# A change to a kernel

A Trainium2 kernel in raw Bass. Each change is traced through the code before it is run; then its result is given, and at the end why.

## The inputs

From the reference program:

~~~python
kernel_name = 'mk_conv_preact_d2_conv_nchw128_r4_5c31e9'
~~~

The reference program's inputs, by name, type and shape:

~~~text
x: float32 [4, 32, 64, 64]
L0_conv_conv_a_w: float32 [16, 32, 3, 3]
L0_conv_conv_a_b: float32 [16]
L0_conv_conv_b_w: float32 [16, 32, 3, 3]
L0_conv_conv_b_b: float32 [16]
L0_conv_bn_a_gamma: float32 [16]
L0_conv_bn_a_beta: float32 [16]
L0_conv_bn_a_mean: float32 [16]
L0_conv_bn_a_var: float32 [16]
L0_conv_bn_b_gamma: float32 [16]
L0_conv_bn_b_beta: float32 [16]
L0_conv_bn_b_mean: float32 [16]
L0_conv_bn_b_var: float32 [16]
L0_conv_att_a_w: float32 [1, 18, 1, 1]
L0_conv_att_a_b: float32 [1]
L0_conv_att_b_w: float32 [1, 18, 1, 1]
L0_conv_att_b_b: float32 [1]
L0_conv_att_bn_a_gamma: float32 [1]
L0_conv_att_bn_a_beta: float32 [1]
L0_conv_att_bn_a_mean: float32 [1]
L0_conv_att_bn_a_var: float32 [1]
L0_conv_att_bn_b_gamma: float32 [1]
L0_conv_att_bn_b_beta: float32 [1]
L0_conv_att_bn_b_mean: float32 [1]
L0_conv_att_bn_b_var: float32 [1]
L0_conv_attn_a_w: float32 [1, 4, 3, 3]
L0_conv_attn_b_w: float32 [1, 4, 3, 3]
L0_conv_scale1: float32 []
L0_conv_scale2: float32 []
L1_conv_offset_w: float32 [18, 32, 3, 3]
L1_conv_offset_b: float32 [18]
L1_conv_mod_w: float32 [9, 32, 3, 3]
L1_conv_mod_b: float32 [9]
L1_conv_weight: float32 [32, 32, 3, 3]
L1_conv_bias: float32 [32]
L1_conv_gamma: float32 [32]
L1_conv_beta: float32 [32]
~~~

## The kernel

This version passes the check below. Parts that the changes do not touch are left out, as marked.

~~~python
import concourse.bass as bass
from concourse import mybir
from contextlib import ExitStack
import numpy as np
B, C, H, W = 4, 32, 64, 64
NPIX = H * W
KK = 9
BR = C // 2
P128 = B * C
PAD_T = 2
XR, XC = H + 6, W + 2
AR = H + 2
CH_ROWS = 8
NCH = H // CH_ROWS
HH = H // 2
NQ = HH // CH_ROWS
NT = B * HH
NOFF = 27
NCOL = B * NOFF
ATT_ROWS = KK * B * 2
POS_ROWS = KK * 4
MAP_ROWS = ATT_ROWS + POS_ROWS
IMLEN = H * AR
NPART = 3
NXP = NPART * B
SELK = NXP * 2 + 2
KW = KK * C
G3 = 3 * C
GW = KK * G3
ZLEAD = 6
ZSLOTS = HH + ZLEAD
MAP_PARTS = ((0, 4, 5), (4, 6, 7), (6, 8, 8))
BR_EPS, ATT_EPS, GN_EPS, BN_EPS = 1e-3, 1e-5, 1e-5, 1e-5
BANK = 512
CREDIT = 4
V_CB, V_GAMMA, V_BETA, V_MEAN, V_VAR, V_ATTW, V_SCALE, V_DBIAS, V_DGAMMA, V_DBETA = range(10)
A_WGH, A_WGW, A_B, A_GAMMA, A_BETA, A_MEAN, A_VAR = range(7)
def conv_deform_kernel(nc, d, out):
    f32 = mybir.dt.float32
    bf16 = mybir.dt.bfloat16
    ALU = mybir.AluOpType
    ACT = mybir.ActivationFunctionType
    AX = mybir.AxisListType
    ds = bass.ds
    ctx = ExitStack()
    with ctx:
        def sb(name, shape, dt=f32):
            return ctx.enter_context(nc.sbuf_tensor(name, shape, dt))
        def sem(name):
            return ctx.enter_context(nc.semaphore(name))
        x_sb = sb("x_sb", [P128, NPIX])
        xpad = sb("xpad", [P128, XR, XC])
        woff = sb("woff", [P128, KK, NCOL])
        wz = sb("wz", [P128, B, KW])
        vec = sb("vec", [P128, 10])
        attp = sb("attp", [MAP_ROWS, 7, 2])
        attt = sb("attt", [MAP_ROWS, 2, 2])
        rowm = sb("rowm", [MAP_ROWS, 5])
        attm = sb("attm", [P128, B * 2])
        attw = sb("attw", [P128, B * 2])
        offb = sb("offb", [P128, NCOL])
        rbias = sb("rbias", [P128, 3])
        warm = sb("warm", [P128, 6])
        bstats = sb("bstats", [P128, 2 * NCH, 6])
        avg4 = sb("avg4", [P128, P128])
        identf = sb("identf", [P128, P128])
        identh = sb("identh", [P128, P128], bf16)
        sel = sb("sel", [SELK, B + 1, P128], bf16)
        small = sb("small", [P128, 64])
        stats = sb("stats", [P128, NCH, 6])
        offs = sb("offs", [P128, HH, NCOL])
        hy = sb("hy", [P128, 3, HH * B * KK])
        stage = sb("stage", [P128, 4, 3, 2 * W])
        dist = sb("dist", [P128, 2, KK * W])
        hx = sb("hx", [P128, 2, KK, 2 * W])
        prod = sb("prod", [P128, 2, GW])
        reach = sb("reach", [P128, HH * B])
        reach_c = sb("reach_c", [P128, 2])
        reach_i = sb("reach_i", [1, NT], mybir.dt.int32)
# ... lines 80 to 84 left out
        far_u = sb("far_u", [P128, KK])
        far_s = sb("far_s", [P128, C])
        zreg = sb("zreg", [P128, ZSLOTS, KW])
        preg = sb("preg", [P128, KK * HH * W], bf16)
        areg = sb("areg", [P128, NPIX])
        wreg = sb("wreg", [P128, NPIX // 2])
        w0 = wreg[:, 0:KK * P128].rearrange("p (k m) -> p k m", k=KK)
        blkm = wreg[0:MAP_ROWS, KK * P128:(KK + 2) * P128].rearrange("p (s m) -> p s m", s=2)
        mapw = wreg[0:MAP_ROWS, (KK + 2) * P128:(KK + 3) * P128]
        tpart = wreg[:, :].bitcast(bf16)
        far_x = wreg[:, 0:3 * P128].rearrange("p (k m) -> p k m", k=3)
        far_z = wreg[:, 3 * P128:3 * P128 + KW]
        far_p = wreg[:, 3 * P128 + KW:3 * P128 + 2 * KW]
        z_sb = zreg
        zflat = zreg[:, :, :].rearrange("p a n -> p (a n)")
        attpad = zflat[0:B * 2, 0:AR * AR]
        im2col = zflat[0:MAP_ROWS, AR * AR:AR * AR + IMLEN]
        out_t = zflat[:, 0:NPIX]
        f_sb = preg[:, 0:2 * NPIX].bitcast(f32)
        px = preg[0:SELK, :].rearrange("p (k n) -> p k n", k=KK)
        acc = areg[:, :].rearrange("p (y b o) -> p y b o", y=HH, b=B)
        parts = areg[:, NPIX // 2:NPIX // 2 + HH * NPART * B * KK // 2].bitcast(bf16)\
            .rearrange("p (y k q b) -> p y k q b", y=HH, k=KK, q=NPART)
        sig = dist[:, :, 0:BANK]
        hyt = prod[:, :, :].rearrange("p a n -> p (a n)")[:, 0:HH * B * KK]
        ps = ctx.enter_context(nc.psum_tensor("ps", [P128, 8 * BANK], f32))
        x_loaded = [sem(f"x_loaded{i}") for i in range(4)]
        w0_zeroed = sem("w0_zeroed")
        zeroed = sem("zeroed")
        w0_loaded = sem("w0_loaded")
        params_loaded = sem("params_loaded")
        map_loaded = sem("map_loaded")
        late_loaded = sem("late_loaded")
        vchain = sem("vchain")
        st_ready = sem("st_ready")
        pool_turns = sem("pool_turns")
        warmed = sem("warmed")
        warm_in = sem("warm_in")
        root_in = sem("root_in")
        root_done = sem("root_done")
        x1_ready = sem("x1_ready")
        rbias_ready = sem("rbias_ready")
        xpad_zeroed = sem("xpad_zeroed")
# ... lines 128 to 141 left out
        norm2 = sem("norm2")
# ... lines 143 to 146 left out
        off_ready = sem("off_ready")
# ... lines 148 to 150 left out
        tp_saved = sem("tp_saved")
        px_ready = sem("px_ready")
        mod_ready = sem("mod_ready")
        hya_ready = sem("hya_ready")
        hy_ready = sem("hy_ready")
        quarter_link = sem("quarter_link")
        zrow_staged = sem("zrow_staged")
        zrow_made = sem("zrow_made")
        zrow_saved = sem("zrow_saved")
        dist_made = sem("dist_made")
        dist_ready = sem("dist_ready")
        g_ready = sem("g_ready")
        g_used = sem("g_used")
# ... lines 164 to 188 left out
        oy_v, ox_v, mod_v = (offv[:, :, :, j, :] for j in range(3))
        def per_tile(ap):
            return ap.rearrange("p (y b k) -> p y b k", y=HH, b=B)
        dist_ps = ps[:, 0:KK * W]
        TAPS = (range(0, BANK // G3), range(BANK // G3, KK))
        def g_ps(u, h):
            at = (2 + 2 * u + h) * BANK
            return ps[:, at:at + len(TAPS[h]) * G3].rearrange("p (k r o) -> p k r o", r=3, o=C)
        tp_ps = ps[0:NPART * B * KK, 4 * BANK:5 * BANK].bitcast(bf16)
        far_ps = ps[:, 2 * BANK:2 * BANK + KW]
        def z_ps(u):
            return ps[:, (6 + u) * BANK:(6 + u) * BANK + KW]
        def pair(row):
            return xpad[:, ds(row, 2, step=HH), :]
        def col(i, n=P128):
            return small[0:n, i:i + 1]
        MV, RSTD, BS, BB, MV2, RSTD2, MVB, SQ, MEANB, DB, VARB, SC, SH, T0, T1 = \
            0, 2, 3, 4, 5, 7, 8, 10, 11, 12, 13, 14, 15, 16, 17
        ROOT_IN, ROOT_OUT, ROOT_TMP = 40, 44, 48
        PX_DMAS = 2 * KK
        NLATE = 2 * B + 5
        NORM1 = NCH // 2
        block = ctx.enter_context(nc.Block())
        FAR = H + 2
        FAR1 = 128
        def far_rows(eng, tile, turn):
            tiles, turns, code = (eng.alloc_register(n) for n in ("far_tiles", "far_turn", "far_code"))
            eng.reg_mov(tiles, 0)
# ... lines 217 to 232 left out
        def _(sync):
            for q in range(4):
                n = NPIX // 4
                sync.dma_start(x_sb[:, q * n:(q + 1) * n], d["x"][:, q * n:(q + 1) * n])\
                    .then_inc(x_loaded[q], 16)
            sync.wait_ge(w0_zeroed, 1)
            for b in range(B):
                s = slice(b * C, (b + 1) * C)
                sync.dma_start(w0[s, :, s], d["w0"]).then_inc(w0_loaded, 16)
            sync.dma_start(im2col[ATT_ROWS:MAP_ROWS, :], d["pos"]).then_inc(pos_loaded, 16)
            sync.wait_ge(zeroed, 2)
            for b in range(B):
                s = slice(b * C, (b + 1) * C)
                sync.dma_start(woff[s, :, b * NOFF:(b + 1) * NOFF], d["woff"]).then_inc(late_loaded, 16)
                sync.dma_start(wz[s, b, :], d["wz"]).then_inc(late_loaded, 16)
            sync.dma_start(offb[:, :], d["offb"]).then_inc(late_loaded, 16)
            sync.dma_start(avg4[:, :], d["avg4"]).then_inc(late_loaded, 16)
            sync.dma_start(identf[:, :], d["identf"]).then_inc(late_loaded, 16)
            sync.dma_start(identh[:, :], d["identh"].bitcast(bf16)).then_inc(late_loaded, 16)
            sync.dma_start(sel[:, :, :], d["sel"].bitcast(bf16)).then_inc(late_loaded, 16)
            for i, (c0, c1, saved) in enumerate(MAP_PARTS):
                sync.wait_ge(att_saved, saved + CREDIT)
                n0, n1 = c0 * CH_ROWS * AR, min(c1 * CH_ROWS * AR, IMLEN - 2)
                for t in range(KK):
                    o = (t // 3) * AR + t % 3
                    sync.dma_start(im2col[t * B * 2:(t + 1) * B * 2, n0:n1],
                                   attpad[:, o + n0:o + n1]).then_inc(im2col_ready[i], 16)
            sync.wait_ge(sig_used, NCH + CREDIT)
            sync.dma_start(px[SELK - 2:SELK, :, :], d["prow"].bitcast(bf16)).then_inc(px_ready, 16)
            n = CH_ROWS * W
            for q in range(NQ):
                sync.wait_ge(px_ready, 16 * (1 + q * PX_DMAS))
                sync.wait_ge(tp_saved, q + 1 + CREDIT)
                for g in range(2):
                    for k in range(KK):
                        sync.dma_start(px[g * NXP:(g + 1) * NXP, k, q * n:(q + 1) * n],
                                       tpart[k * NXP:(k + 1) * NXP,
                                             g * HH * W + q * n:g * HH * W + (q + 1) * n])\
                            .then_inc(px_ready, 16)
            for c in range(NCH):
                sync.wait_ge(res_ready, c + 1)
                sync.dma_start(out[:, c * BANK:(c + 1) * BANK], x_sb[:, c * BANK:(c + 1) * BANK])\
                    .then_inc(stored, 16)
            sync.wait_ge(stored, 16 * NCH)
        @block.gpsimd
        def _(pool):
            pool.memset(w0[:, :, :], 0.0).then_inc(w0_zeroed, 1)
            pool.memset(xpad[:, :, :], 0.0).then_inc(xpad_zeroed, 1)
            pool.memset(woff[:, :, :], 0.0).then_inc(zeroed, 1)
            pool.memset(wz[:, :, :], 0.0).then_inc(zeroed, 1)
            pool.memset(attpad, 0.0).then_inc(attpad_zeroed, 1)
            pool.memset(hx[:, :, :, :], 0.0).then_inc(hx_zeroed, 1)
            def stage_row(slot, row):
                for dx in range(3):
                    pool.tensor_copy(stage[:, slot, dx, :].rearrange("p (g x) -> p g x", g=2),
                                     pair(row)[:, :, dx:dx + W]).then_inc(row_staged, 1)
            pool.wait_ge(norm2, 2)
            for row in (2, 3, 4):
                pool.wait_ge(off_ready, row - 2 + CREDIT)
                stage_row(row % 4, row + PAD_T)
            pool.wait_ge(norm2, 4)
            with pool.Fori(1, HH // 4) as iy:
                y = iy * 4
                for u in range(4):
                    pool.wait_ge(off_ready, y + (u - 1 + CREDIT))
                    pool.sem_inc(pool_turns, 1)
                    stage_row((u + 1) % 4, y + (u + 1 + PAD_T))
            def stage_z(n, u, row):
                pool.wait_ge(zrow_made, n + (CREDIT - 1))
                pool.sem_inc(pool_turns, 1)
                pool.tensor_copy(stage[:, u, 0, :].rearrange("p (g x) -> p g x", g=2),
                                 pair(row)[:, :, 1:1 + W]).then_inc(zrow_staged, 1)
            pool.wait_ge(off_ready, HH + CREDIT)
            with pool.Fori(0, B) as b:
                with pool.Fori(0, ZSLOTS // 2) as iy:
                    for u in range(2):
                        stage_z(b * ZSLOTS + iy * 2 + u, u, iy * 2 + u)
            far_row = pool.alloc_register("far_row")
            def far_stage(b, y, row, sign, n):
                pool.wait_ge(far_zmade, n + CREDIT)
                pool.sem_inc(pool_turns, 1)
                for ky in range(3):
                    for g in range(2):
                        at = y + (g * HH + ky - 1 + PAD_T) + (row if sign > 0 else row * -1)
                        pool.reg_alu(far_row, at + FAR, FAR + PAD_T - 1, ALU.max)
                        pool.reg_alu(far_row, far_row, FAR + PAD_T + H, ALU.min)
                        pool.reg_alu(far_row, far_row, FAR, ALU.subtract)
                        r = pool.snap(far_row, min_val=PAD_T - 1, max_val=PAD_T + H)
                        pool.tensor_copy(far_x[:, ky, g * W:(g + 1) * W],
                                         xpad[:, ds(r, 1), 1:1 + W].rearrange("p a x -> p (a x)"))\
                            .then_inc(far_staged, 1)
            pool.wait_ge(reach_ready, 2)
            pool.wait_ge(px_ready, 16 * (1 + NQ * PX_DMAS))
            far_rows(pool, lambda b, y, n: None, far_stage)
        @block.tensor
        def _(pe):
            pe.wait_ge(norm1, 1)
            pe.wait_ge(w0_loaded, 16 * B)
            def conv_chunk(c, u):
                for t in range(KK):
                    rows = xpad[:, ds(c * CH_ROWS + (PAD_T - 1 + t // 3), CH_ROWS), t % 3:t % 3 + W]
                    mm = pe.matmul(ps[:, u * BANK:(u + 1) * BANK], w0[:, t, :], rows,
                                   start=t == 0, stop=t == KK - 1)
                mm.then_inc(conv_ready, 1)
            def att_chunk(c, u):
                pe.wait_ge(f_ready, c + (1 + CREDIT))
                pe.wait_ge(att_saved, c + (CREDIT - 1))
                pe.matmul(ps[0:B * 2, (2 + u) * BANK:(3 + u) * BANK], attw[:, :],
                          f_sb[:, ds(c * BANK, BANK)], start=True, stop=True).then_inc(att_ready, 1)
            def map_chunk(c, u):
                pe.wait_ge(sig_ready, c + (CREDIT - 1))
                rows = im2col[:, ds(c * (CH_ROWS * AR), CH_ROWS * AR)]\
                    .rearrange("p (r x) -> p r x", x=AR)[:, :, 0:W]
                pe.matmul(ps[:, (4 + u) * BANK:(5 + u) * BANK], mapw[:, :], rows,
                          start=True, stop=True).then_inc(map_ready, 1)
            conv_chunk(0, 0)
            pe.wait_ge(attw_ready, 1)
# ... lines 350 to 363 left out
            pe.wait_ge(norm1, NORM1)
            pe.wait_ge(f_ready, NCH - 2 + CREDIT)
            conv_chunk(NCH - 1, 1)
            att_chunk(NCH - 1, 1)
# ... lines 368 to 372 left out
            def conv_quarter(q):
                for u in range(CH_ROWS):
                    rows = q * (3 * CH_ROWS) + u * 3
                    if not (isinstance(rows, int) and rows == 0):
                        pe.wait_ge(row_staged, rows)
                    pe.wait_ge(off_saved, q * CH_ROWS + (u - 4 + CREDIT + 1))
                    for t in range(KK):
                        mm = pe.matmul(ps[:, (u % 4) * BANK:(u % 4) * BANK + NCOL],
                                       stage[:, (u + t // 3 - 1) % 4, t % 3, :],
                                       woff[:, t, :], start=t == 0, stop=t == KK - 1)
                    mm.then_inc(off_ready, 1)
            def parts_quarter(q):
                pe.wait_ge(parts_ready, q + 1)
                pe.wait_ge(tp_saved, q + CREDIT)
                for i in range(CH_ROWS):
                    mm = pe.transpose(tp_ps[:, i * P128:(i + 1) * P128],
                                      parts[:, ds(q * CH_ROWS + i, 1), :, :, :]
                                      .rearrange("p y k q b -> p (y k q b)"), identh[:, :])
                mm.then_inc(tp_ready, 1)
            pe.wait_ge(first_staged, 9)
            conv_quarter(0)
            with pe.Fori(1, NQ) as q:
                conv_quarter(q)
                parts_quarter(q - 1)
            pe.wait_ge(reach_in, NQ)
            pe.transpose(ps[:, 6 * BANK:6 * BANK + P128], reach[:, :], identf[:, :]).then_inc(reach_t, 1)
            parts_quarter(NQ - 1)
            pe.wait_ge(reach_col, 1)
            pe.matmul(ps[0:1, 7 * BANK:7 * BANK + P128], reach_c[:, 1:2], identf[:, :],
                      start=True, stop=True).then_inc(reach_row, 1)
            pe.wait_ge(reach_read, 1)
            def px_wait(y):
                pe.wait_ge(px_ready, (y // CH_ROWS) * (16 * PX_DMAS) + 16 * (1 + PX_DMAS))
            def distance(b, y):
                w = sel[:, ds(b, 1), :].rearrange("p a n -> p (a n)")
                first = BANK // W
                for k0, k1 in ((first, KK), (0, first)):
                    mm = pe.matmul(dist_ps[:, k0 * W:k1 * W], w, px[:, k0:k1, ds(y * W, W)],
                                   start=True, stop=True)
                mm.then_inc(dist_made, 1)
            def z_row(b, n, u):
                pe.wait_ge(zrow_staged, n + 1)
                pe.wait_ge(zrow_saved, n + (CREDIT - 1))
                pe.matmul(z_ps(u), stage[:, u, 0, :], wz[:, ds(b, 1), :],
                          start=True, stop=True).then_inc(zrow_made, 1)
            px_wait(0)
            distance(0, 0)
            pe.wait_ge(dist_ready, 1)
            distance(0, 1)
            with pe.Fori(0, B) as b:
                for j in range(ZLEAD):
                    z_row(b, b * ZSLOTS + j, j % 2)
                with pe.Fori(0, HH // 2) as iy:
                    y = iy * 2
                    for u in range(2):
                        pe.wait_ge(dist_ready, b * HH + y + (u + 2))
                        px_wait((y + (u + 2)) % HH)
                        distance(b + (y + (u + 2)) // HH, (y + (u + 2)) % HH)
                        z_row(b, b * ZSLOTS + y + (ZLEAD + u), u)
                        pe.wait_ge(hx_ready, b * (2 * HH) + y * 2 + (2 * u + 2))
                        pe.wait_ge(g_used, b * HH + y + (u - 1 + CREDIT))
                        pe.wait_ge(zrow_saved, b * ZSLOTS + y + (u + 5 + CREDIT))
                        for h in range(2):
                            for i, k in enumerate(TAPS[h]):
                                mm = pe.matmul(g_ps(u, h)[:, i, :, :], hx[:, u, k, :],
                                               z_sb[:, ds(y + (u + k // 3), 3), k * C:(k + 1) * C],
                                               start=True, stop=True)
                        mm.then_inc(g_ready, 1)
            def far_tile(b, y, n):
                pe.wait_ge(dist_ready, n + (NT + 2))
                distance(b, y)
            def far_turn(b, y, row, sign, n):
                pe.wait_ge(far_staged, n * 6 + 6)
                for ky in range(3):
                    s = slice(ky * 3 * C, (ky + 1) * 3 * C)
                    mm = pe.matmul(z_ps(0)[:, s], far_x[:, ky, :],
                                   wz[:, ds(b, 1), s], start=True, stop=True)
                mm.then_inc(far_zmade, 1)
                pe.wait_ge(far_zsaved, n + 1)
                pe.wait_ge(far_used, n + CREDIT)
                for k in range(KK):
                    mm = pe.matmul(far_ps[:, k * C:(k + 1) * C], hx[:, 0, k, :],
                                   far_z[:, k * C:(k + 1) * C], start=True, stop=True)
                mm.then_inc(far_made, 1)
            pe.wait_ge(acc_ready, NT)
            pe.wait_ge(px_ready, 16 * (1 + NQ * PX_DMAS))
            far_rows(pe, far_tile, far_turn)
            pe.wait_ge(acc_final, 1)
            pe.wait_ge(dist_ready, NT + 2)
            for c in range(NCH):
                if c >= 2:
                    pe.wait_ge(outt_saved, c - 1)
                for i in range(4):
                    mm = pe.transpose(ps[:, (c % 2) * BANK + i * P128:(c % 2) * BANK + (i + 1) * P128],
                                      acc[:, 4 * c + i, :, :].rearrange("p b o -> p (b o)"), identf[:, :])
                mm.then_inc(outt_made, 1)
            pe.wait_ge(bst_ready, 1)
            pe.matmul(ps[:, 2 * BANK:2 * BANK + 1], avg4[:, :], col(MVB), start=True, stop=True)\
# ... lines 471 to 475 left out
        def _(act):
# ... lines 477 to 485 left out
            def root(i, n=P128, w=1):
                act.wait_ge(root_in, i + 1)
                act.activation(small[0:n, ROOT_OUT:ROOT_OUT + w], small[0:n, ROOT_IN:ROOT_IN + w],
                               ACT.Sqrt).then_inc(root_done, 1)
# ... lines 490 to 494 left out
            def save_branches(c, u):
                act.wait_ge(conv_ready, c + 1)
                act.activation(f_sb[:, ds(c * BANK, BANK)], ps[:, u * BANK:(u + 1) * BANK],
                               ACT.Identity, bias=col(BB), scale=col(BS)).then_inc(f_ready, 1)
            def sigmoid_map(c, u):
                act.wait_ge(map_ready, c + 1)
                act.wait_ge(sig_used, c + (CREDIT - 1))
                act.activation(sig[:, u, :], ps[:, (4 + u) * BANK:(5 + u) * BANK], ACT.Sigmoid)\
                    .then_inc(sig_ready, 1)
# ... lines 504 to 516 left out
            with act.Fori(0, NQ) as q:
                rows = ds(q * CH_ROWS, CH_ROWS)
                act.wait_ge(off_saved, q * CH_ROWS + (CH_ROWS + CREDIT))
                act.activation(mod_v[:, rows], mod_v[:, rows], ACT.Sigmoid).then_inc(mod_ready, 1)
                for r in range(3):
                    act.activation(per_tile(hy[:, r, :])[:, rows], oy_v[:, rows], ACT.Abs,
# ... lines 523 to 527 left out
            def distance(t, u):
                act.wait_ge(dist_made, t + 1)
                act.activation(dist[:, u, :], dist_ps, ACT.Abs).then_inc(dist_ready, 1)
            def weights(t, u):
                act.wait_ge(dist_ready, t + 1)
                act.wait_ge(g_ready, t + (CREDIT - 1))
                for g in range(2):
                    s = slice(g * W, (g + 1) * W)
                    act.activation(hx[s, u, :, s], dist[s, u, :].rearrange("p (k x) -> p k x", k=KK),
                                   ACT.Relu, bias=rbias[s, 0:1], scale=-1.0).then_inc(hx_ready, 1)
            def save_z(n, slot, u):
                act.wait_ge(zrow_made, n + (1 + CREDIT))
                act.activation(z_sb[:, ds(slot, 1), :], z_ps(u), ACT.Copy).then_inc(zrow_saved, 1)
            act.wait_ge(hx_zeroed, 1)
            distance(0, 0)
            weights(0, 0)
            distance(1, 1)
            with act.Fori(0, B) as b:
                for j in range(ZLEAD):
                    save_z(b * ZSLOTS + j, j, j % 2)
                with act.Fori(0, HH // 2) as iy:
                    y = iy * 2
# ... lines 550 to 553 left out
            def far_tile(b, y, n):
                act.wait_ge(dist_made, n + (NT + 3))
                act.activation(dist[:, 0, :], dist_ps, ACT.Abs).then_inc(dist_ready, 1)
                act.wait_ge(dist_ready, n + (NT + 3))
                for g in range(2):
                    s = slice(g * W, (g + 1) * W)
                    act.activation(hx[s, 0, :, s], dist[s, 0, :].rearrange("p (k x) -> p k x", k=KK),
                                   ACT.Relu, bias=rbias[s, 0:1], scale=-1.0).then_inc(hx_ready, 1)
            def far_turn(b, y, row, sign, n):
                act.wait_ge(far_zmade, n + (1 + CREDIT))
                act.activation(far_z[:, :], z_ps(0), ACT.Copy).then_inc(far_zsaved, 1)
            act.wait_ge(reach_ready, 2)
            far_rows(act, far_tile, far_turn)
# ... lines 567 to 580 left out
        def _(vector):
            links = 0
            roots = 0
            def chain(ins):
                nonlocal links
                links += 1
                ins.then_inc(vchain, 1)
                vector.wait_ge(vchain, links)
            def rstd(dst, var, eps):
                nonlocal roots
                n, w = dst.shape
                v, r, t = (small[0:n, i:i + w] for i in (ROOT_IN, ROOT_OUT, ROOT_TMP))
                vector.tensor_scalar(v, var, eps, None, ALU.add).then_inc(root_in, 1)
                roots += 1
                vector.wait_ge(root_done, roots)
                chain(vector.reciprocal(dst, r))
                chain(vector.tensor_tensor(t, dst, dst, ALU.mult))
                chain(vector.scalar_tensor_tensor(t, t, -0.5, v, ALU.mult, ALU.mult))
                chain(vector.scalar_tensor_tensor(dst, t, 1.5, dst, ALU.add, ALU.mult))
# ... lines 600 to 605 left out
            for c in range(NCH):
                if c % 2 == 0:
                    vector.wait_ge(x_loaded[c // 2], 16)
                vector.bn_stats(stats[:, c, :], x_sb[:, c * BANK:(c + 1) * BANK]).then_inc(st_ready, 1)
            vector.wait_ge(st_ready, NCH)
            chain(vector.bn_aggr(small[:, MV:MV + 2], stats[:, :, :]))
            rstd(col(RSTD), col(MV + 1), GN_EPS)
# ... lines 613 to 616 left out
            for r0, r1 in zip(ends[:-1], ends[1:]):
                vector.tensor_scalar(inner[:, r0:r1, :], x3[:, r0:r1, :], col(MV), col(RSTD),
                                     ALU.subtract, ALU.mult).then_inc(norm1, 1)
            vector.wait_ge(params_loaded, 32)
            p_ = lambda i: vec[:, i:i + 1]
# ... lines 622 to 629 left out
            R = MAP_ROWS
# ... lines 631 to 633 left out
            M_ATT, M_GH, M_GW, M_PR, M_ONE = (rowm[:, i:i + 1] for i in range(5))
# ... lines 635 to 644 left out
            chain(vector.scalar_tensor_tensor(t1, attt[:, 1, :], M_GW, t1, ALU.mult, ALU.add))
            chain(vector.scalar_tensor_tensor(t1, attt[:, 1, :], M_PR, t1, ALU.mult, ALU.add))
            chain(vector.tensor_tensor(u_, u_, t1, ALU.add))
            chain(vector.tensor_scalar(mapw[:, :], blkm[:, 0, :], small[0:R, 23:24], None, ALU.mult))
            vector.scalar_tensor_tensor(mapw[:, :], blkm[:, 1, :], small[0:R, 24:25], mapw[:, :],
                                        ALU.mult, ALU.add).then_inc(mapw_ready, 1)
            vector.wait_ge(attpad_zeroed, 1)
            att3 = attpad.rearrange("p (r x) -> p r x", x=AR)
            def save_att(c, u):
                vector.wait_ge(att_ready, c + 1)
                vector.tensor_copy(att3[:, ds(c * CH_ROWS + 1, CH_ROWS), 1:1 + W],
                                   ps[0:B * 2, (2 + u) * BANK:(3 + u) * BANK]
                                   .rearrange("p (r x) -> p r x", x=W)).then_inc(att_saved, 1)
# ... lines 658 to 677 left out
            for c in range(MAP_PARTS[0][1], NCH, 2):
                add_branches(c)
            vector.wait_ge(st_ready, 2 * NCH)
            chain(vector.bn_aggr(small[:, MV2:MV2 + 2], stats[:, :, :]))
            rstd(col(RSTD2), col(MV2 + 1), GN_EPS)
            pieces2 = ((0, CH_ROWS), (HH - 1, HH + CH_ROWS), (CH_ROWS, HH - 1), (HH + CH_ROWS, H))
            for i, (r0, r1) in enumerate(pieces2):
                vector.tensor_scalar(inner[:, r0:r1, :], x3[:, r0:r1, :], col(MV2),
                                     col(RSTD2), ALU.subtract, ALU.mult).then_inc(norm2, 1)
                if i == 1:
                    vector.wait_ge(norm2, 2)
                    for slot, row in ((3, PAD_T - 1), (0, PAD_T), (1, PAD_T + 1)):
                        for dx in range(3):
                            vector.tensor_copy(stage[:, slot, dx, :].rearrange("p (g x) -> p g x", g=2),
                                               pair(row)[:, :, dx:dx + W]).then_inc(first_staged, 1)
            vector.wait_ge(late_loaded, 16 * NLATE)
            links_q = 6
            def link(ins, q, n):
                ins.then_inc(quarter_link, 1)
                vector.wait_ge(quarter_link, q * links_q + (n + 1))
            def offsets(q):
                y = q * CH_ROWS
                for u in range(CH_ROWS):
                    vector.wait_ge(off_ready, y + (u + 1 + CREDIT))
                    vector.tensor_tensor(offs[:, ds(y + u, 1), :],
                                         ps[:, (u % 4) * BANK:(u % 4) * BANK + NCOL],
                                         offb[:, :], ALU.add).then_inc(off_saved, 1)
                vector.wait_ge(off_saved, y + (CH_ROWS + CREDIT))
                rows = ds(y, CH_ROWS)
                vector.tensor_reduce(reach[:, :].rearrange("p (y b) -> p y b", b=B)[:, rows],
                                     oy_v[:, rows], AX.X, ALU.max,
                                     apply_absolute_value=True).then_inc(reach_in, 1)
                rest = hyt[:, 0:CH_ROWS * B * KK].rearrange("p (y b k) -> p y b k", y=CH_ROWS, b=B)
                part = [parts[:, rows, :, i, :].rearrange("p y k b -> p y b k") for i in range(NPART)]
                link(vector.tensor_copy(part[0], ox_v[:, rows]), q, 0)
                link(vector.tensor_tensor(rest, ox_v[:, rows], part[0], ALU.subtract), q, 1)
                link(vector.tensor_copy(part[1], rest), q, 2)
                vector.tensor_tensor(part[2], rest, part[1], ALU.subtract).then_inc(parts_ready, 1)
            def vertical_weights(q):
                rows = ds(q * CH_ROWS, CH_ROWS)
                vector.wait_ge(mod_ready, q + 1)
                for r in range(3):
                    hyr = per_tile(hy[:, r, :])[:, rows]
                    vector.wait_ge(hya_ready, q * 3 + (r + 1))
                    link(vector.tensor_scalar(hyr, hyr, -1.0, 0.0, ALU.add, ALU.min), q, 3 + r)
                    vector.scalar_tensor_tensor(hyr, hyr, -2.0, mod_v[:, rows], ALU.mult, ALU.mult)\
                        .then_inc(hy_ready, 1)
            with vector.Fori(0, NQ - 1) as q:
                offsets(q)
                vertical_weights(q)
            offsets(NQ - 1)
            vector.wait_ge(reach_t, 1)
            chain(vector.tensor_reduce(reach_c[:, 0:1], ps[:, 6 * BANK:6 * BANK + P128], AX.X, ALU.max))
            chain(vector.tensor_scalar(reach_c[:, 1:2], reach_c[:, 0:1], float(FAR - 1), None, ALU.min))
# ... lines 732 to 748 left out
            vector.tensor_copy(next_far[:, :], far_code[:, 1, 0:NT + 1]).then_inc(reach_ready, 2)
            vector.wait_ge(hy_ready, NQ * 3)
            with vector.Fori(0, B) as b:
                with vector.Fori(0, HH // 2) as iy:
# ... lines 753 to 767 left out
            def far_tile(b, y, n):
                vector.memset(far_r[:, :], 1.0).then_inc(far_turns, 1)
            def far_turn(b, y, row, sign, n):
                oy = offs[:, ds(y, 1), ds(b * NOFF, KK)].rearrange("p a k -> p (a k)")
                mod = offs[:, ds(y, 1), ds(b * NOFF + 2 * KK, KK)].rearrange("p a k -> p (a k)")
# ... lines 773 to 803 left out
            for c in range(NCH):
                vector.wait_ge(outt_saved, c + 1)
                for g in range(2):
                    vector.bn_stats(bstats[:, 2 * c + g, :],
                                    ot[:, g, 4 * c:4 * c + 4, :].rearrange("p y x -> p (y x)"))\
                        .then_inc(st_ready, 1)
            vector.wait_ge(st_ready, 4 * NCH)
            chain(vector.bn_aggr(small[:, MVB:MVB + 2], bstats[:, :, :]))
            vector.tensor_copy(col(62), col(MVB)).then_inc(bst_ready, 1)
# ... lines 813 to 820 left out
            chain(vector.tensor_tensor(col(T0), col(MEANB), col(SC), ALU.mult))
            vector.tensor_tensor(col(SH), p_(V_DBETA), col(T0), ALU.subtract).then_inc(bnc_ready, 1)
            for c in range(NCH):
                s = slice(c * BANK, (c + 1) * BANK)
# ... lines 825 to 827 left out
def _lay_out(i):
# ... lines 829 to 832 left out
    def bf(v):
        return (np.ascontiguousarray(v, f).view(np.uint32) >> 16).astype(np.uint16)
# ... lines 835 to 843 left out
    d["vec"] = np.tile(np.stack(cols, 1), (B, 1))
    ow, ob = L1("offset_w"), L1("offset_b")
    d["woff"] = taps(np.concatenate([ow[0::2], ow[1::2], L1("mod_w")])).transpose(1, 2, 0)
    d["offb"] = np.tile(np.concatenate([ob[0::2], ob[1::2], L1("mod_b")]), (P128, B))
    d["wz"] = taps(L1("weight")).transpose(1, 2, 0).reshape(C, KW)
# ... lines 849 to 851 left out
    d["attp"] = np.tile(np.array(per, f).T[None], (MAP_ROWS, 1, 1))
    tap = np.concatenate([np.repeat(np.arange(KK), B * 2), np.repeat(np.arange(KK), 4)])
    chan = np.concatenate([np.zeros(ATT_ROWS, int), np.tile([1, 2, 3, 0], KK)])
    attn = np.stack([taps(L0("attn_a_w"))[0], taps(L0("attn_b_w"))[0]])
    d["attt"] = np.stack([attn[:, 0, tap], attn[:, chan, tap]]).transpose(2, 0, 1)
    kind = np.concatenate([np.zeros(ATT_ROWS, int), np.tile([1, 2, 3, 4], KK)])
# ... lines 858 to 860 left out
    rb = np.concatenate([np.tile(np.repeat(np.arange(B), 2), KK), np.full(POS_ROWS, -1)])
    rbr = np.concatenate([np.tile([0, 1], KK * B), np.full(POS_ROWS, -1)])
# ... lines 863 to 883 left out
        for part in range(NPART):
# ... lines 885 to 894 left out
def kernel(**inputs):
# ... lines 896 to 899 left out
    arrays, aps = {}, {}
    for name, v in data.items():
        arrays[f"in_{name}"] = v
        aps[name] = nc.dram_tensor(f"in_{name}", v.shape, mybir.dt.from_np(v.dtype),
                                   kind="ExternalInput").ap()
    out = nc.dram_tensor("out", (P128, NPIX), mybir.dt.float32, kind="ExternalOutput").ap()
    conv_deform_kernel(nc, aps, out)
    r = run(nc, [arrays], core_ids=[0])
    return r.results[0]["out"].reshape(B, C, H, W)
~~~

## The check

Each version is built for the chip and then run in the instruction-level simulator with its race detector on. The run must end, and the outputs must be finite and agree with the reference within bounds. A version can fail by a data race, a semaphore race, a deadlock, NaN or inf, wrong values, a read of memory that it has not written, or a refusal by the build. The simulator fills memory that was never written with NaN and refuses most reads of bytes that still belong to an earlier tile.

## Change 1, to the kernel above

~~~diff
--- before.py
+++ after.py
@@ -27,6 +27,7 @@
 KW = KK * C
 G3 = 3 * C
 GW = KK * G3
+ZPIECE = 10
 ZLEAD = 6
 ZSLOTS = HH + ZLEAD
 MAP_PARTS = ((0, 4, 5), (4, 6, 7), (6, 8, 8))
@@ -35,7 +36,7 @@
 CREDIT = 4
 V_CB, V_GAMMA, V_BETA, V_MEAN, V_VAR, V_ATTW, V_SCALE, V_DBIAS, V_DGAMMA, V_DBETA = range(10)
 A_WGH, A_WGW, A_B, A_GAMMA, A_BETA, A_MEAN, A_VAR = range(7)
-def conv_deform_kernel(nc, d, out):
+def conv_deform_kernel(nc, d, scratch, out):
     f32 = mybir.dt.float32
     bf16 = mybir.dt.bfloat16
     ALU = mybir.AluOpType
@@ -50,7 +51,6 @@
             return ctx.enter_context(nc.semaphore(name))
         x_sb = sb("x_sb", [P128, NPIX])
         xpad = sb("xpad", [P128, XR, XC])
-        woff = sb("woff", [P128, KK, NCOL])
         wz = sb("wz", [P128, B, KW])
         vec = sb("vec", [P128, 10])
         attp = sb("attp", [MAP_ROWS, 7, 2])
@@ -61,7 +61,6 @@
         offb = sb("offb", [P128, NCOL])
         rbias = sb("rbias", [P128, 3])
         warm = sb("warm", [P128, 6])
-        bstats = sb("bstats", [P128, 2 * NCH, 6])
         avg4 = sb("avg4", [P128, P128])
         identf = sb("identf", [P128, P128])
         identh = sb("identh", [P128, P128], bf16)
@@ -70,7 +69,7 @@
         stats = sb("stats", [P128, NCH, 6])
         offs = sb("offs", [P128, HH, NCOL])
         hy = sb("hy", [P128, 3, HH * B * KK])
-        stage = sb("stage", [P128, 4, 3, 2 * W])
+        wzp = sb("wzp", [P128, 2, KW], bf16)
         dist = sb("dist", [P128, 2, KK * W])
         hx = sb("hx", [P128, 2, KK, 2 * W])
         prod = sb("prod", [P128, 2, GW])
@@ -88,6 +87,7 @@
         preg = sb("preg", [P128, KK * HH * W], bf16)
         areg = sb("areg", [P128, NPIX])
         wreg = sb("wreg", [P128, NPIX // 2])
+        sreg = sb("sreg", [P128, 4 * 3 * 2 * W + KK * NCOL])
         w0 = wreg[:, 0:KK * P128].rearrange("p (k m) -> p k m", k=KK)
         blkm = wreg[0:MAP_ROWS, KK * P128:(KK + 2) * P128].rearrange("p (s m) -> p s m", s=2)
         mapw = wreg[0:MAP_ROWS, (KK + 2) * P128:(KK + 3) * P128]
@@ -95,10 +95,19 @@
         far_x = wreg[:, 0:3 * P128].rearrange("p (k m) -> p k m", k=3)
         far_z = wreg[:, 3 * P128:3 * P128 + KW]
         far_p = wreg[:, 3 * P128 + KW:3 * P128 + 2 * KW]
+        stage = sreg[:, 0:12 * P128].rearrange("p (s x n) -> p s x n", s=4, x=3)
+        woff = sreg[:, 12 * P128:12 * P128 + KK * NCOL].rearrange("p (k n) -> p k n", k=KK)
+        xs_sb = sreg[:, 0:ZSLOTS * P128 // 2].bitcast(bf16)
         z_sb = zreg
         zflat = zreg[:, :, :].rearrange("p a n -> p (a n)")
         attpad = zflat[0:B * 2, 0:AR * AR]
         im2col = zflat[0:MAP_ROWS, AR * AR:AR * AR + IMLEN]
+        wz_rep = zflat[:, AR * AR + IMLEN:AR * AR + IMLEN + KW]
+        wz_rest = zflat[:, AR * AR + IMLEN + KW:AR * AR + IMLEN + 2 * KW]
+        wz_parts = zflat[:, AR * AR + IMLEN + 2 * KW:AR * AR + IMLEN + 3 * KW + KW // 2].bitcast(bf16)\
+            .rearrange("p (q n) -> p q n", q=3)
+        xparts = zflat[:, 0:NPART * ZSLOTS * W].bitcast(bf16).rearrange("p (q n) -> p q n", q=NPART)
+        xrest = zflat[:, NPART * ZSLOTS * W:NPART * ZSLOTS * W + ZPIECE * P128]
         out_t = zflat[:, 0:NPIX]
         f_sb = preg[:, 0:2 * NPIX].bitcast(f32)
         px = preg[0:SELK, :].rearrange("p (k n) -> p k n", k=KK)
@@ -106,6 +115,7 @@
         parts = areg[:, NPIX // 2:NPIX // 2 + HH * NPART * B * KK // 2].bitcast(bf16)\
             .rearrange("p (y k q b) -> p y k q b", y=HH, k=KK, q=NPART)
         sig = dist[:, :, 0:BANK]
+        bstats = dist[:, 0, 0:2 * NCH * 6].rearrange("p (c s) -> p c s", s=6)
         hyt = prod[:, :, :].rearrange("p a n -> p (a n)")[:, 0:HH * B * KK]
         ps = ctx.enter_context(nc.psum_tensor("ps", [P128, 8 * BANK], f32))
         x_loaded = [sem(f"x_loaded{i}") for i in range(4)]
@@ -118,6 +128,7 @@
         vchain = sem("vchain")
         st_ready = sem("st_ready")
         pool_turns = sem("pool_turns")
+        load_turns = sem("load_turns")
         warmed = sem("warmed")
         warm_in = sem("warm_in")
         root_in = sem("root_in")
@@ -154,7 +165,12 @@
         hya_ready = sem("hya_ready")
         hy_ready = sem("hy_ready")
         quarter_link = sem("quarter_link")
-        zrow_staged = sem("zrow_staged")
+        split = sem("split")
+        wz_loaded = sem("wz_loaded")
+        wzp_ready = sem("wzp_ready")
+        xparts_ready = sem("xparts_ready")
+        xparts_stored = sem("xparts_stored")
+        xs_loaded = sem("xs_loaded")
         zrow_made = sem("zrow_made")
         zrow_saved = sem("zrow_saved")
         dist_made = sem("dist_made")
@@ -207,6 +223,7 @@
         ROOT_IN, ROOT_OUT, ROOT_TMP = 40, 44, 48
         PX_DMAS = 2 * KK
         NLATE = 2 * B + 5
+        PIECES = [(q * ZPIECE, min((q + 1) * ZPIECE, ZSLOTS)) for q in range(NQ)]
         NORM1 = NCH // 2
         block = ctx.enter_context(nc.Block())
         FAR = H + 2
@@ -240,6 +257,8 @@
                 s = slice(b * C, (b + 1) * C)
                 sync.dma_start(w0[s, :, s], d["w0"]).then_inc(w0_loaded, 16)
             sync.dma_start(im2col[ATT_ROWS:MAP_ROWS, :], d["pos"]).then_inc(pos_loaded, 16)
+            for i in range(4):
+                sync.dma_start(wz_rep[i * C:(i + 1) * C, :], d["wz"]).then_inc(wz_loaded, 16)
             sync.wait_ge(zeroed, 2)
             for b in range(B):
                 s = slice(b * C, (b + 1) * C)
@@ -259,8 +278,21 @@
                                    attpad[:, o + n0:o + n1]).then_inc(im2col_ready[i], 16)
             sync.wait_ge(sig_used, NCH + CREDIT)
             sync.dma_start(px[SELK - 2:SELK, :, :], d["prow"].bitcast(bf16)).then_inc(px_ready, 16)
-            n = CH_ROWS * W
-            for q in range(NQ):
+            def store_parts(q):
+                sync.wait_ge(xparts_ready, 2 * (q + 1))
+                for b in range(B):
+                    sync.dma_start(scratch.rearrange("(b q c) f -> b c q f", b=B, q=NPART)
+                                   [b, :, :, PIECES[q][0] * P128:PIECES[q][1] * P128],
+                                   xparts[b * C:(b + 1) * C, :, PIECES[q][0] * P128:PIECES[q][1] * P128])\
+                        .then_inc(xparts_stored, 16)
+            def load_piece(b, q):
+                f0, f1 = PIECES[q][0] * P128, PIECES[q][1] * P128
+                rows = scratch.rearrange("(b r) f -> b r f", b=B)[ds(b, 1), :, f0:f1]\
+                    .rearrange("b r f -> (b r) f")
+                sync.dma_start(xs_sb[0:NPART * C, f0:f1], rows).then_inc(xs_loaded, 16)
+                sync.dma_start(xs_sb[NPART * C:P128, f0:f1], rows[0:C, :]).then_inc(xs_loaded, 16)
+            def regroup_offsets(q):
+                n = CH_ROWS * W
                 sync.wait_ge(px_ready, 16 * (1 + q * PX_DMAS))
                 sync.wait_ge(tp_saved, q + 1 + CREDIT)
                 for g in range(2):
@@ -269,6 +301,26 @@
                                        tpart[k * NXP:(k + 1) * NXP,
                                              g * HH * W + q * n:g * HH * W + (q + 1) * n])\
                             .then_inc(px_ready, 16)
+            for q in range(NQ - 1):
+                regroup_offsets(q)
+                store_parts(q)
+            sync.wait_ge(off_ready, HH + CREDIT)
+            sync.wait_ge(xparts_stored, 16 * B * (NQ - 1))
+            for q in range(NQ):
+                if q == 2:
+                    regroup_offsets(NQ - 1)
+                    store_parts(NQ - 1)
+                    sync.wait_ge(xparts_stored, 16 * B * NQ)
+                if q > 0:
+                    sync.wait_ge(xs_loaded, 32 * q)
+                load_piece(0, q)
+            with sync.Fori(1, B) as b:
+                for q in range(NQ):
+                    sync.wait_ge(zrow_made, b * ZSLOTS + (PIECES[q][1] - ZSLOTS + CREDIT))
+                    sync.sem_inc(load_turns, 1)
+                    sync.wait_ge(xs_loaded, b * (32 * NQ) + 32 * q)
+                    sync.sem_inc(load_turns, 1)
+                    load_piece(b, q)
             for c in range(NCH):
                 sync.wait_ge(res_ready, c + 1)
                 sync.dma_start(out[:, c * BANK:(c + 1) * BANK], x_sb[:, c * BANK:(c + 1) * BANK])\
@@ -297,16 +349,6 @@
                     pool.wait_ge(off_ready, y + (u - 1 + CREDIT))
                     pool.sem_inc(pool_turns, 1)
                     stage_row((u + 1) % 4, y + (u + 1 + PAD_T))
-            def stage_z(n, u, row):
-                pool.wait_ge(zrow_made, n + (CREDIT - 1))
-                pool.sem_inc(pool_turns, 1)
-                pool.tensor_copy(stage[:, u, 0, :].rearrange("p (g x) -> p g x", g=2),
-                                 pair(row)[:, :, 1:1 + W]).then_inc(zrow_staged, 1)
-            pool.wait_ge(off_ready, HH + CREDIT)
-            with pool.Fori(0, B) as b:
-                with pool.Fori(0, ZSLOTS // 2) as iy:
-                    for u in range(2):
-                        stage_z(b * ZSLOTS + iy * 2 + u, u, iy * 2 + u)
             far_row = pool.alloc_register("far_row")
             def far_stage(b, y, row, sign, n):
                 pool.wait_ge(far_zmade, n + CREDIT)
@@ -411,24 +453,27 @@
                                    start=True, stop=True)
                 mm.then_inc(dist_made, 1)
             def z_row(b, n, u):
-                pe.wait_ge(zrow_staged, n + 1)
-                pe.wait_ge(zrow_saved, n + (CREDIT - 1))
-                pe.matmul(z_ps(u), stage[:, u, 0, :], wz[:, ds(b, 1), :],
-                          start=True, stop=True).then_inc(zrow_made, 1)
+                pe.wait_ge(xs_loaded, b * (32 * NQ) + (n // ZPIECE) * 32 + 32)
+                pe.wait_ge(zrow_saved, b * ZSLOTS + n + (CREDIT - 1))
+                for i in range(2):
+                    mm = pe.matmul(z_ps(u), xs_sb[:, ds(n * P128, P128)], wzp[:, i, :],
+                                   start=i == 0, stop=i == 1)
+                mm.then_inc(zrow_made, 1)
+            pe.wait_ge(wzp_ready, 4)
             px_wait(0)
             distance(0, 0)
             pe.wait_ge(dist_ready, 1)
             distance(0, 1)
             with pe.Fori(0, B) as b:
                 for j in range(ZLEAD):
-                    z_row(b, b * ZSLOTS + j, j % 2)
+                    z_row(b, j, j % 2)
                 with pe.Fori(0, HH // 2) as iy:
                     y = iy * 2
                     for u in range(2):
                         pe.wait_ge(dist_ready, b * HH + y + (u + 2))
                         px_wait((y + (u + 2)) % HH)
                         distance(b + (y + (u + 2)) // HH, (y + (u + 2)) % HH)
-                        z_row(b, b * ZSLOTS + y + (ZLEAD + u), u)
+                        z_row(b, y + (ZLEAD + u), u)
                         pe.wait_ge(hx_ready, b * (2 * HH) + y * 2 + (2 * u + 2))
                         pe.wait_ge(g_used, b * HH + y + (u - 1 + CREDIT))
                         pe.wait_ge(zrow_saved, b * ZSLOTS + y + (u + 5 + CREDIT))
@@ -648,6 +693,16 @@
             chain(vector.tensor_scalar(mapw[:, :], blkm[:, 0, :], small[0:R, 23:24], None, ALU.mult))
             vector.scalar_tensor_tensor(mapw[:, :], blkm[:, 1, :], small[0:R, 24:25], mapw[:, :],
                                         ALU.mult, ALU.add).then_inc(mapw_ready, 1)
+            vector.wait_ge(wz_loaded, 16 * 4)
+            wzq = [wz_parts[:, i, :] for i in range(3)]
+            chain(vector.tensor_copy(wzq[0], wz_rep))
+            chain(vector.tensor_tensor(wz_rest, wz_rep, wzq[0], ALU.subtract))
+            chain(vector.tensor_copy(wzq[1], wz_rest))
+            chain(vector.tensor_tensor(wzq[2], wz_rest, wzq[1], ALU.subtract))
+            chain(vector.memset(wzp[:, 1, :], 0.0))
+            for i, group, part in ((0, slice(0, 3 * C), 0), (0, slice(3 * C, 4 * C), 1),
+                                   (1, slice(0, C), 2), (1, slice(C, 2 * C), 1)):
+                vector.tensor_copy(wzp[group, i, :], wz_parts[group, part, :]).then_inc(wzp_ready, 1)
             vector.wait_ge(attpad_zeroed, 1)
             att3 = attpad.rearrange("p (r x) -> p r x", x=AR)
             def save_att(c, u):
@@ -695,6 +750,24 @@
             def link(ins, q, n):
                 ins.then_inc(quarter_link, 1)
                 vector.wait_ge(quarter_link, q * links_q + (n + 1))
+            def split_rows(q, step):
+                n = PIECES[q][1] - PIECES[q][0] if isinstance(q, int) else ZPIECE
+                src = [xpad[:, ds(q * ZPIECE + g * HH, n), 1:1 + W] for g in range(2)]
+                rest = xrest[:, 0:n * P128].rearrange("p (n g x) -> p g n x", g=2, x=W)
+                dst = [xparts[:, i, ds(q * (ZPIECE * P128), n * P128)]
+                       .rearrange("p (n g x) -> p g n x", g=2, x=W) for i in range(NPART)]
+                if step > 0:
+                    vector.wait_ge(split, q * 6 + 2 * step)
+                for g in range(2):
+                    if step == 0:
+                        vector.tensor_copy(dst[0][:, g], src[g]).then_inc(split, 1)
+                    elif step == 1:
+                        vector.tensor_tensor(rest[:, g], src[g], dst[0][:, g], ALU.subtract).then_inc(split, 1)
+                    elif step == 2:
+                        vector.tensor_copy(dst[1][:, g], rest[:, g]).then_inc(split, 1)
+                    else:
+                        vector.tensor_tensor(dst[2][:, g], rest[:, g], dst[1][:, g],
+                                             ALU.subtract).then_inc(xparts_ready, 1)
             def offsets(q):
                 y = q * CH_ROWS
                 for u in range(CH_ROWS):
@@ -702,6 +775,8 @@
                     vector.tensor_tensor(offs[:, ds(y + u, 1), :],
                                          ps[:, (u % 4) * BANK:(u % 4) * BANK + NCOL],
                                          offb[:, :], ALU.add).then_inc(off_saved, 1)
+                    if u % 2 == 0:
+                        split_rows(q, u // 2)
                 vector.wait_ge(off_saved, y + (CH_ROWS + CREDIT))
                 rows = ds(y, CH_ROWS)
                 vector.tensor_reduce(reach[:, :].rearrange("p (y b) -> p y b", b=B)[:, rows],
@@ -903,6 +978,7 @@
         aps[name] = nc.dram_tensor(f"in_{name}", v.shape, mybir.dt.from_np(v.dtype),
                                    kind="ExternalInput").ap()
     out = nc.dram_tensor("out", (P128, NPIX), mybir.dt.float32, kind="ExternalOutput").ap()
-    conv_deform_kernel(nc, aps, out)
+    scratch = nc.dram_tensor("scratch", (B * NPART * C, ZSLOTS * P128), mybir.dt.bfloat16).ap()
+    conv_deform_kernel(nc, aps, scratch, out)
     r = run(nc, [arrays], core_ids=[0])
     return r.results[0]["out"].reshape(B, C, H, W)
~~~

### Trace

1. The diff, in order.
- Constants: `ZPIECE = 10`; a `scratch` argument.
- SBUF: `woff`, `stage` and `bstats` lose their own tensors; `wzp` [128, 2, 288] bf16 and `sreg` are added. `stage`, `woff` and `xs_sb` are views of `sreg`.
- Views of `zflat`: `wz_rep`, `wz_rest`, `wz_parts`, `xparts`, `xrest`. `bstats` becomes a view of `dist` slot 0.
- Semaphores: `load_turns`, `split`, `wz_loaded`, `wzp_ready`, `xparts_ready`, `xparts_stored`, `xs_loaded` come; `zrow_staged` goes.
- Sync: four `wz_rep` loads; `regroup_offsets`, `store_parts`, `load_piece`, and a new order of them.
- Pool: `stage_z` and its loop go.
- PE: `z_row` reads `xs_sb` and `wzp`, two bf16 matmuls.
- Vector: builds `wzp`; `split_rows` inside `offsets`.
- Host: DRAM `scratch` (384, 4864) bf16.

2. Space. The two removed tensors were 6144 + 3888 = 10032 bytes, which equals `sreg` (2508 * 4). `wzp` adds 1152, `bstats` frees 384, so growth is 768. The printed tensors add up to 209124 bytes of the about 208 KiB that the Trainium skill's SBUF page calls usable. That leaves about 3,700 bytes for the tensors on lines 80 to 84, which are left out. `far_code` and `next_far` would take some 2.5 KB. No overflow is shown.

3. View bounds. `zflat` has 38 * 288 = 10944 floats. `wz_rep` starts at 4356 + 4224 = 8580; `wz_parts` covers 9156 to 9588. `xparts` covers 0 to 7296, `xrest` 7296 to 8576. `xs_sb` needs 2432 of 2508 floats. All fit.

4. `wzp`. Four loads give `wz_loaded` 64, the vector waits 64, and each split step is chained. The memset of `wzp[:, 1, :]` is chained before the two slot-1 copies. Four increments meet `pe.wait_ge(wzp_ready, 4)`. Group by group the products are x0w0, x1w0, x2w0, x0w1 in matmul 0 and x0w2, x1w1 in matmul 1, with `start` only at i = 0. The second x0 group comes from `rows[0:C, :]`. The algebra is right, and bf16 operands into fp32 PSUM are legal.

5. Do the `xparts` writes hit live `attpad` or `im2col`? The splits come after the second `bn_aggr`, which needs every branch added, hence every map matmul done. The order is indirect but present, although `add_branches` itself is partly left out.

6. `split_rows` counts. Steps 0, 1 and 2 give two `split` increments each, six per quarter; waits are q*6 + 2, 4, 6. Step 3 gives `xparts_ready` 2 per quarter, matching `2 * (q + 1)`. Source rows run 0..37 and 32..69 of 70, borders zeroed.

7. Are the `xpad` rows read by the first split ordered after their writers? Step 0 at q = 0, u = 0 reads `xpad[:, ds(0 + g * HH, 10), ...]`: rows 0..9 and 32..41, inner rows 0..7 and 30..39. `pieces2` writes inner 0..8, 31..40, then 8..31, then 40..64. Inner row 30 belongs to the third piece. The vector's only printed wait on these is `wait_ge(norm2, 2)`, after the second piece. `late_loaded` counts DMAs. `off_ready` of row 0 comes from a PE that waited `first_staged` 9, which covers only the first two pieces. So no semaphore puts the third piece's completion before the read of inner row 30. The Trainium skill's VectorE page says DRAIN does not make a same-engine read-after-write safe and that a semaphore or an intervening op removes the stale read; one `tensor_tensor` stands between, so the bytes may well be right, but there is no semaphore edge.

8. `sreg` reuse. `load_piece(0, 0)` overwrites `stage`; before it stands `sync.wait_ge(off_ready, HH + CREDIT)`, which is 36, the last offset row. PE readers of `stage` and `woff` are finished, and so are pool's staging copies that they consumed. Closed by that line.

9. Later loads for b = 1, q = 0: the wait is 38 + 10 - 38 + 4 = 14, so ten rows of batch 0 were made and piece 0 is free. The last, b = 3, q = 3: 114 + 38 - 38 + 4 = 118, 114 rows. `xs_loaded` is awaited at b*128 + 32q before each new pair, so only one pair is in flight and PE thresholds are unambiguous. `zrow_staged` has no printed waiter left.

10. `xparts` shares `zreg` with `z_sb`, which ACT's `save_z` overwrites. Are all stores complete by then? Pieces 0 to 2 are: `wait_ge(xparts_stored, 16 * B * (NQ - 1))`, 192, precedes the first load. Piece 3 is not stored there. Sync issues `load_piece(0, 0)`, waits 32, issues `load_piece(0, 1)`, and only at `q == 2` runs `regroup_offsets(3)`, `store_parts(3)` and the wait for 256.

11. Addresses. Piece 3 is bf16 elements 3840..4863 of each part, floats 1920..2432, 4352..4864 and 6784..7296. Slot s of `z_sb` is floats 288s..288s+288, so slot 6 is 1728..2016 and overlaps part 0 of piece 3 on the same partitions.

12. Can slot 6 be saved before the store? `z_row(0, 6, 0)` waits `xs_loaded` 32 (6 // 10 = 0) and `zrow_saved` 9. Before it stands `px_wait(2)`, which is 16 * 19 and needs quarter 0 only. `dist_ready` 2 and `reach_read` concern PE, ACT and vector. `save_z` then waits `zrow_made`. None of these follows `xparts_stored` 256; the first wait that does is row 20's `xs_loaded` 96. Slots 6 to 8 may therefore be written while the piece 3 DMAs read floats 1920..2432, and slots 15 and 16 reach part 1 the same way. Even waiting for the full `px_ready` in hidden lines would not help, because the store is issued after the regroup.

13. Vector writes of piece 3 against slot 6: PE waits `reach_read`, which follows the vector's last `offsets(3)`. That pair is ordered. The DMA read is not.

14. `bstats` in `dist` slot 0: its writes follow `outt_saved`, after `acc_final` and after PE's `dist_ready` wait. No late reader is printed.

15. No deadlock shows: `regroup_offsets(2)` needs `parts_quarter(2)`, which PE runs after `conv_quarter(3)`, and that needs nothing from the stores. Weighing: two accesses lack ordering. The read of inner row 30 comes first in time; the store of piece 3 against `save_z` slots 6 to 19 crosses a DMA and ACT, with no ordering line at all. Wrong values could follow, but the unordered access would be met first. The forecast is a data race.

Verdict before the run: it fails with a data race (chance of passing: 7 in 100).

### Result

The version failed with a data race.

~~~text
RaceCondition: Single-core race (core 0)
READ(xpad) without proper synchronization with prior op WRITE(xpad) which is DVE instruction #109, but this READ is only synchronized with DVE instructions through #108.
Prior Instruction I-2367 : DVE TensorScalarPtr out=[dt.float32@xpad_set+661:[[4620, 128], [66, 23], [1, 64]]] in=[dt.float32@x_sb_set+512:[[4096, 128], [1, 1472]], dt.float32@small_set+5:[[64, 128], [1, 1]], dt.float32@small_set+7:[[64, 128], [1, 1]]] op0=AluOpType.subtract reverse0=False op1=AluOpType.mult reverse1=False apply_transpose=False is_tensor_scalar_addr=False is_scalar_tensor_tensor=False is_tensor_tensor_scan=False negate_second_output=False  update:S[norm2]++1
Current Instruction I-2404 : DVE TensorCopy out=[dt.bfloat16@zreg_set:R[DVE_tmp_2419][[21888, 128], [128, 10], [1, 64]]] in=[dt.float32@xpad_set:R[DVE_tmp_2413][[4620, 128], [66, 10], [1, 64]]]  update:S[split]++1
~~~

## Trying a fix

Step 7 found it: `DVE instruction #109`, I-2367, is the third `norm2` piece, 23 rows from xpad row 10 through 32; I-2404, the first split copy, reads row 32. A repair supplies `norm2` 4. Steps 10 to 12 found the other missing order, cured by an ACT wait for `xparts_stored` 256.

~~~diff
--- before.py
+++ after.py
@@ -588,4 +588,5 @@
             weights(0, 0)
             distance(1, 1)
+            act.wait_ge(xparts_stored, 16 * B * NQ)
             with act.Fori(0, B) as b:
                 for j in range(ZLEAD):
@@ -747,4 +748,5 @@
                                                pair(row)[:, :, dx:dx + W]).then_inc(first_staged, 1)
             vector.wait_ge(late_loaded, 16 * NLATE)
+            vector.wait_ge(norm2, 4)
             links_q = 6
             def link(ins, q, n):
~~~

All four pieces increment `norm2`, so the vector wait for 4 covers every xpad row the splits read. The ACT wait counts all 16 store DMAs, hence no `save_z` can overtake a store. Sync reaches the last store without any z row, so no cycle shows, provided the left-out save of the last transposed quarter stands earlier, which is likely. No space is added. A third fault behind left-out lines is the main risk, and the smaller one. Chance of passing: 80 in 100.

The patched version passed the check.

The run confirms that the patched version meets no fault in the check; it was not run on a chip. Both accesses are ordered, though no run tested the ACT hunk alone. At q = 0 three pieces suffice, and slots 0 to 5 miss piece 3, so both waits order slightly more than needed. "the first split copy, reads row 32" holds only for g = 1. "covers every xpad row" is too wide: the increments stand for the rows that the four pieces wrote, while Pool's memset wrote the border rows, and the vector's wait for it lies in lines left out.

## Why change 1 failed

The deciding rule, from the message, is that same-engine order does not synchronize a read with an earlier write: a wait or an explicit drain must cover the last piece that the read touches. Before the change the vector did not read `xpad` here, and Pool's loop waited for `norm2` 4. The VectorE page agrees that DRAIN does not suffice, but measured one intervening op as enough. Three intervene here, so this pair likely troubles only the checker.

The trace in hindsight. The forecast was right, and step 7 decided it with inner row 30 (`xpad` row 32). Step 7 is false where it says "one `tensor_tensor` stands between": the fourth piece's `tensor_scalar`, that `tensor_tensor` and the g = 0 copy do. Step 15 is too wide where it names "slots 6 to 19": of these only slots 6 to 8, 15 and 16 overlap piece 3.

Steps 10 to 12 name a second race, piece 3's store against `save_z`. No run shows it. The patched version lacks it: `act.wait_ge(xparts_stored, 16 * B * NQ)` holds ACT back for 256.

Step 5 rested on `add_branches`, step 13 on the unprinted increment of `reach_read`, step 2 on unprinted tensors; its 209124 recounts correctly. The failing run shows that the build accepted the space, and the pass shows no fault in the order of step 5. It does not test step 13's reliance on `reach_read`, because the added ACT wait also orders the vector's piece 3 writes before `save_z`, through `xparts_ready` and the stores.

To carry over. When a change makes an engine read a buffer that the same engine wrote in several pieces, map the read's rows, including every second-half copy, onto the pieces, and find a wait or an explicit drain that covers the last piece touched.
